# A change to a kernel

A Trainium2 kernel in raw Bass. Each change is traced through the code before it is run; then its result is given, and at the end why.

## The inputs

From the reference program:

~~~python
kernel_name = 'mk_adaln_d2_jaxref_r8_933ce2'
~~~

The reference program's inputs, by name, type and shape:

~~~text
L0_attn_hidden_states: float32 [1, 1024, 256]
L0_attn_q_a_w: float32 [192, 256]
L0_attn_q_a_ln_w: float32 [192]
L0_attn_q_b_w: float32 [3072, 192]
L0_attn_kv_a_w: float32 [1088, 256]
L0_attn_kv_a_ln_w: float32 [64]
L0_attn_kv_b_w: float32 [4096, 64]
L0_attn_o_w: float32 [256, 2048]
L0_attn_sp_q_w: float32 [256, 256]
L0_attn_sp_k_w: float32 [256, 256]
L0_attn_sp_v_w: float32 [256, 256]
L0_attn_sp_o_w: float32 [256, 256]
L0_attn_gate_w: float32 [2, 256]
L0_attn_gate_b: float32 [2]
L0_ffn_Wg: float32 [8, 256, 256]
L0_ffn_Wu: float32 [8, 256, 256]
L0_ffn_Wd: float32 [8, 256, 256]
L0_ffn_Wr: float32 [256, 8]
L0_ffn_temperature: float32 [1]
L0_c: float32 [1, 256]
L0_wmod: float32 [256, 1536]
L1_attn_Wq: float32 [256, 256]
L1_attn_bq: float32 [256]
L1_attn_Wk: float32 [256, 256]
L1_attn_bk: float32 [256]
L1_attn_Wv: float32 [256, 256]
L1_attn_bv: float32 [256]
L1_attn_Wo: float32 [256, 256]
L1_attn_bo: float32 [256]
L1_ffn_shared_w1: float32 [2, 256, 176]
L1_ffn_shared_b1: float32 [2, 176]
L1_ffn_shared_w2: float32 [2, 176, 256]
L1_ffn_shared_b2: float32 [2, 256]
L1_ffn_routed_w1: float32 [16, 256, 176]
L1_ffn_routed_b1: float32 [16, 176]
L1_ffn_routed_w2: float32 [16, 176, 256]
L1_ffn_routed_b2: float32 [16, 256]
L1_ffn_centroids: float32 [16, 256]
L1_ffn_bias: float32 [16]
L1_c: float32 [1, 256]
L1_wmod: float32 [256, 1536]
~~~

## The kernel

This version passes the check below. Parts that the changes do not touch are left out, as marked.

~~~python
import math
import numpy as np
import concourse.bass as bass
from concourse import mybir
F32 = mybir.dt.float32
F32R = mybir.dt.float32r
BF16 = mybir.dt.bfloat16
ALU = mybir.AluOpType
ACT = mybir.ActivationFunctionType
AX = mybir.AxisListType.X
T, D, NT = 1024, 256, 8
H = 16
NE0, NE1, NS1, FF1 = 8, 16, 2, 176
NF = 25
NEG = -1e30
SC0 = 192.0 ** -0.5
G_LO = float(np.float32(0.5 - np.log(4.0 / 3.0)))
G_C = float(np.float32(1.0 / np.e))
def pair_half(l, w):
    quad, half = (w // 4, w // 2 % 2) if l == 0 else (w // 2 % 4, w // 8)
    return 2 * quad + w % 2, half
# ... lines 22 to 30 stand in the diff
        count[step[0]] = count.get(step[0], 0) + 1
        number[step] = count[step[0]]
    return number
def max_steps():
    return [(a, j, kh, 512) for a in range(2) for j in range(4) for kh in range(2)]
def attention_order(lag, at_begin, at_step, evac):
# ... lines 37 to 49 left out
    for u in range(nu):
# ... lines 51 to 55 left out
        for k in range(nk):
# ... lines 57 to 63 left out
            for _ in range(due_now // 2):
                order.append(todo.pop(0))
                due_now -= 1
            order.append(("st", u, a, kt))
# ... lines 68 to 70 left out
            for _ in range(due_now):
# ... lines 72 to 102 left out
def pattern_order():
    lead = 6
    maxima = [("max", w, j, kh) for w in range(16) for j in range(4) for kh in range(2)]
# ... lines 106 to 108 left out
    def one_max():
        n = 128 - len(maxima)
        order.append(maxima.pop(0))
# ... lines 112 to 115 left out
    for n in range(16 + lead):
# ... lines 117 to 119 left out
        for _ in range(2 if n < 4 else 1):
# ... lines 121 to 123 left out
    for s in range(128):
        u, kt, pr = s // 16, s % 16 // 2, s % 2
        order.append(("st", u, pr, kt))
# ... lines 127 to 131 left out
        if maxima:
            one_max()
            if not maxima:
# ... lines 135 to 139 left out
        if pr == 1:
# ... lines 141 to 147 left out
def experts_order():
# ... lines 149 to 152 left out
        for half in range(2):
            for m in range(2):
                order.append(("up", x, half, m))
                order += [("down", x - 1, 4 * half + 2 * m + i) for i in range(2)]
# ... lines 157 to 163 stand in the diff
        order.append(maxima.pop(0))
        w, n = order[-1][1], len(pair_max(1, order[-1][1]))
        left = sum(m[1] == w for m in maxima)
# ... lines 167 to 175 left out
    for s, (w, pr, kt) in enumerate(steps):
        order.append(("st", w // 2, pr, kt))
        if s == 1:
            order.append(("clear",))
        while maxima and done < lead + s + 1 + min(s, 32) // 4:
            one_max()
# ... lines 182 to 188 stand in the diff
        order.extend(b[1] for b in behind if b[0] == s)
    order.extend(b[1] for b in sorted(behind) if b[0] >= len(steps))
    return order
# ... lines 192 to 200 left out
FIRST = (R0, R1, R2, Q0, Q1, R3)
def program(nc, a, out):
    def sem(name):
        return nc.alloc_semaphore(name)
# ... lines 205 to 207 left out
    def sb(name, shape, dt, at=None):
        if at is None:
            at = base[0]
            base[0] += size_of(shape, dt)
        return nc.alloc_sbuf_tensor_at(name, list(shape), dt, offset=at)
    class Region:
        def __init__(self, at):
            self.at = at
        def sb(self, name, shape, dt):
            t = nc.alloc_sbuf_tensor_at(name, list(shape), dt, offset=self.at)
            self.at += size_of(shape, dt)
            assert self.at <= 229344, (name, self.at)
            return t
    wide = [nc.alloc_psum_tensor(f"bank{2 * i}", [128, 2, 512], F32) for i in range(2)]
    bank = [wide[i // 2][:, i % 2, :] for i in range(4)] + [nc.alloc_psum_tensor(f"bank{i}", [128, 512], F32)[:] for i in range(4, 8)]
    x = sb("x", [128, NT, D], F32)
    hT = sb("hT", [128, 2, T], F32)
    HTP = base[0]
    hTh = sb("hTh", [128, 2, T], F32R)
    hTl = sb("hTl", [128, 2, T], F32R)
    idf = sb("idf", [128, 128], F32)
    idr = sb("idr", [128, 128], F32R)
    ones1 = sb("ones1", [128, 64], F32)
    idb = sb("idb", [128, 128], BF16)
    maskq = sb("maskq", [128, 128], BF16)
    maskk = sb("maskk", [128, 128], BF16)
    dmask = sb("dmask", [11, 4, 128], F32)
    esum4 = sb("esum4", [128, 68], F32)
    nm = sb("nm", [128, 2, 8], F32)
    rcp4 = sb("rcp4", [128, 2, 16], F32)
    ones3 = sb("ones3", [128, 128], F32)
    tri = sb("tri", [128, 16, 16], F32)
    modc = sb("modc", [128, 2, 12], F32)
    gab = sb("gab", [128, 4, D], F32)
    HN = base[0]
    hn = sb("hn", [128, 2, D], F32)
# ... lines 244 to 247 left out
    mp = sb("mp", [128, 3, 2, 4, 2], F32)
    mcat = sb("mcat", [128, 2, 2, 11], F32)
    mbf = sb("mbf", [128, 2, 4], BF16)
    cc = sb("cc", [128, 2, 2], F32)
    sc_ = sb("sc_", [128, 2, 2], F32)
    rcp = sb("rcp", [128, 2, 4], F32)
    PHASE = base[0]
    A = Region(PHASE)
    KV = A.at
    cosT = A.sb("cosT", [128, T], F32)
    sinT = A.sb("sinT", [128, T], F32)
    W0A = A.at
    w0a = A.sb("w0a", [128, 2, 258], F32)
    WSP = A.at
    wsp = A.sb("wsp", [128, 4, 2, 256], F32)
    WKPE = A.at
# ... lines 264 to 269 left out
    MP = Region(A.at)
    L = Region(A.at)
    A.at += 6144
    LNW = A.at
    lnw = A.sb("lnw", [128, 256], F32)
    qmTa = A.sb("qmTa", [128, T], F32)
    qmTb = A.sb("qmTb", [128, T], F32)
    kvT = A.sb("kvT", [128, T], F32)
# ... lines 278 to 280 left out
    pctx = sb("pctx", [128, NT, D], F32, at=HTP)
    raw = sb("raw", [128, NT, 256], F32, at=HTP + 4 * NT * D)
    OTa = [sb(f"OTa{i}", [128, 512], F32, at=HTP + 4 * NT * D + 2048 * i) for i in range(2)]
    S0 = A.at
    PB = Region(S0 + 64 * 1024)
    Pb = [PB.sb(f"Pb{i}", [128, 512], F32) for i in range(9)]
    PBE = PB.at
    vx = PB.sb("vx", [128, NT, 16 * 17], F32)
    qst2 = sb("qstr", [128, 8, T], F32R, at=S0)
    kst2 = sb("kstr", [128, 8, T], F32R, at=S0 + 32 * 1024)
    PJ = Region(S0 + 64 * 1024)
    stg2 = [sb(f"stgr{i}", [128, 2, T], F32R, at=PJ.at + 8 * 1024 * i) for i in range(2)]
# ... lines 293 to 306 left out
    mc = [sb("mc0", [128, 4, 128], F32R, at=HN), L.sb("mc1", [128, 4, 128], F32R)]
    Pbp = Pb[:9] + [sb(f"Pb{i}", [128, 512], F32, at=HTP + 12 * 1024 + 2048 * (i - 12)) for i in (12, 13)]
    S2 = Region(S0)
    QKh, QKl = [[None] * 4, [None] * 4], [[None] * 4, [None] * 4]
    for QK, part in ((QKh, "h"), (QKl, "l")):
        for i2 in range(2):
            for n in range(2):
                for i in (2 * i2, 2 * i2 + 1):
                    QK[n][i] = S2.sb(f"qk{n}{part}{i}", [128, T], F32R)
    M0 = Region(WSP)
    t12 = M0.sb("t12", [128, 2, 512], F32)
    Rt = M0.sb("Rt", [128, 512], F32)
    hn1 = sb("hn1", [128, 4, D], F32, at=WSP)
    M1 = Region(W0A)
    mrow = [M1.sb(f"mrow{i}", [128, 512], BF16) for i in range(2)]
    M1 = Region(LNW)
# ... lines 323 to 325 left out
    M2 = Region(PBE - 2048)
    OTm = [M2.sb(f"OTm{i}", [128, 512], F32) for i in range(2)]
    Pbm = Pb[:8] + [M2.sb(f"Pb{i}", [128, 512], F32) for i in range(9, 12)]
    assert M2.at <= PBE + 8 * 1088
    Ps = [MP.sb(f"Ps{i}", [128, 512], F32) for i in range(3)] + [sb("Ps3", [128, 512], F32, at=HN)]
    cT0 = sb("cT0", [128, 4, 2, 128], F32, at=HTP + 12 * 1024)
    cT = sb("cT1", [128, 4, 2, 128], F32, at=S0)
    cTt = sb("cTt1", [128, 4, D], F32, at=S0 + 4096)
    F = Region(PHASE)
    G = Region(S0)
# ... lines 336 to 338 left out
    G = Region(S0 + 32 * 1024)
# ... lines 340 to 342 left out
    G = Region(S0 + 16 * 1024)
# ... lines 344 to 346 left out
    G = Region(S0 + 48 * 1024)
# ... lines 348 to 350 left out
    gt1 = G.sb("gt1", [128, 2, 256], F32)
    acc0 = F.sb("acc0", [128, NT, D], F32)
    w1a = F.sb("w1a", [128, 4, 2, 256], F32)
# ... lines 354 to 360 stand in the diff
    assert F.at <= S0
    E = Region(S0 + 16 * 1024)
    cen = E.sb("cen", [128, 2, 16], F32)
# ... lines 364 to 371 left out
    g3 = E.sb("g3", [128, T], BF16)
    gT = E.sb("gT", [18, T], F32)
# ... lines 374 to 380 left out
    h1h = [E.sb(f"h1h{i}", [128, T], F32R) for i in range(2)]
    h1l = [E.sb(f"h1l{i}", [128, T], F32R) for i in range(2)]
    fin = E.sb("fin", [128, 2, 512], F32)
    scratch = [nc.dram_tensor("scratch", (512, 2, T), F32, kind="Internal").ap(),
               nc.dram_tensor("scratch1", (512, 2, T), F32, kind="Internal").ap()]
# ... lines 386 to 486 left out
    def act_hT(e, n, half):
# ... lines 488 to 490 left out
        for k in range(2):
            e.activation(hT[:, k, cs], turn_bank(n, half, k)[:], ACT.Identity, bias=modc[:, layer, s0 + k:s0 + k + 1],
                         scale=modc[:, layer, s0 + 2 + k:s0 + 3 + k]).then_inc(hT_ok, 1)
# ... lines 494 to 561 left out
    def sp_stack2(e, l, g):
# ... lines 563 to 567 left out
        for n, (st, parts) in enumerate(((qst2, (0, 1, 0)), (kst2, (0, 0, 1)))):
            for par in range(2):
                rows = scratch[l][n * 256 + 32 * p0:n * 256 + 32 * p1, :, :].rearrange(
                    "(p a d) c t -> a c d p t", a=2, d=16)
                for row, part in zip((0, 16, 48), parts):
                    row += 64 * par
                    e.dma_start(st[row:row + 16, p0:p1, :].bitcast(F32), rows[par, part]).then_inc(stacked[g], 16)
    def pool_stack2(e, l, hps):
        n = (hps.start, 8 + 2 * hps.start)[l]
        for par in range(2):
            r, top = (slice(64 * par + 32, 64 * par + 32 + rows) for rows in (16, 2))
            for st, value in ((qst2, 1.0 * l), (kst2, 1.0 - l)):
                e.memset(st[r, hps, :].bitcast(F32), value).then_inc(ones2, 1)
                n += 1
                e.wait_ge(ones2, n)
                if l:
                    e.memset(st[top, hps, :].bitcast(F32), 1.0 - value).then_inc(ones2, 1)
# ... lines 585 to 606 left out
    def pool_vx_ones(e, l):
        e.memset(vx[:].rearrange("p i (h c) -> p (i h) c", c=17)[:, :, 16:17], 1.0).then_inc(vx_one, 1)
    d_w2, d_k, d_w3, d_w4, d_cs = sem("d_w2"), sem("d_k"), [sem("d_w30"), sem("d_w31")], sem("d_w4"), sem("d_cs")
# ... lines 610 to 641 left out
    def dve_scales(e, step):
        if step == 0:
# ... lines 644 to 646 left out
            e.tensor_tensor(gw_[:], gw_[:], gsb[:].unsqueeze(1).to_broadcast([128, NT, 2]), ALU.add).then_inc(gat_v, 1)
            e.wait_ge(gat_v, 1)
            e.tensor_reduce(gm_[:], gw_[:], AX, ALU.max).then_inc(gat_v, 1)
# ... lines 650 to 655 left out
        else:
            e.wait_ge(gat_s, 1)
            e.tensor_reduce(gm_[:], gw_[:], AX, ALU.add).then_inc(gat_v, 1)
# ... lines 659 to 661 left out
            e.tensor_tensor(gat[:], gw_[:], gm_[:].unsqueeze(2).to_broadcast([128, NT, 2]), ALU.mult).then_inc(gat_v, 1)
    def act_scales(e):
# ... lines 664 to 666 left out
        e.activation(gw_[:], gw_[:], ACT.Exp).then_inc(gat_s, 1)
    def pool_latents(e):
# ... lines 669 to 674 left out
        e.tensor_tensor(kvx[:], raw[:, :, 192:256], rq[:, :, 1:2].to_broadcast([128, NT, 64]), ALU.mult).then_inc(kvx_ok, 1)
        for i in range(NT):
# ... lines 677 to 680 left out
            e.tensor_tensor(qkv[:, z, 192:320].rearrange("p (a c) -> p a c", a=2),
                            raw[:, i, 192:256].unsqueeze(1).to_broadcast([128, 2, 64]),
                            rq[:, i, 1:2].unsqueeze(2).to_broadcast([128, 2, 64]), ALU.mult).then_inc(qkv_ok, 1)
# ... lines 684 to 707 left out
    def pe_fold(e, step):
# ... lines 709 to 727 left out
        else:
            rows, _, h0, c0 = fold_rows(g - 4)
# ... lines 730 to 738 left out
    def act_fold(e, step):
# ... lines 740 to 745 left out
        else:
            rows, dst, h0, _ = fold_rows(g - 4)
# ... lines 748 to 751 left out
    PATTERN, MAIN, CAUSAL = pattern_order(), main_order(), causal_order()
    NO_M = numbered(MAIN)
    def tile_table(order, banks_at):
        out, had, n = {}, {}, 0
        for s in order:
            if s[0] == "st":
                banks = banks_at(s[1])
                b = banks[n % len(banks)]
                out[s] = (n, b, had.get(b))
                had[b] = n
                n += 1
        return out
    def max_table(order, banks):
        out, had, n = {}, {}, 0
        for s in order:
            if s[0] == "max":
                b = banks[n % len(banks)]
                out[s] = (b, had.get(b))
                had[b] = n
# ... lines 771 to 787 left out
    neg_ok, st_mm, exp_ok, pv_mm, ot_ok = ([sem(f"{n}16"), sem(f"{n}m")] for n in (
        "neg_ok", "st_mm", "exp_ok", "pv_mm", "ot_ok"))
    mx_mm, mp_ok, tr_mm, b6_ok, neg_v, ev_v, clear_ok, mcat_ok = (sem(n) for n in (
        "mx_mm", "mp_ok", "tr_mm", "b6_ok", "neg_v", "ev_v", "clear_ok", "mcat_ok"))
    def dve_neg(e, u, last):
        dst, low = mcat[:, u % 2, :, 3:7], mcat[:, u % 2, :, 7:11]
        e.wait_ge(mp_ok, last)
        e.tensor_reduce(dst, mp[:, u % 3, :, :, :], AX, ALU.max, negate=True).then_inc(neg_v, 1)
# ... lines 796 to 806 left out
    def masked_row(e, o, h):
        return e.tensor_tensor(
            o.rearrange("p (j c) -> p j c", j=4),
            bank[6][0:11, 128 * h:128 * h + 128].unsqueeze(1).to_broadcast([11, 4, 128]), dmask[:], ALU.mult)
    rp_mm, rp_sw, rp_cos, rp_sin, rp_sum, rp_hi, rp_lo, lt_mm, lt_hi, lt_lo, key_hi, key_lo = (sem(n) for n in (
# ... lines 812 to 817 stand in the diff
        slot_, turn_ = 1, 0
        if l_ == 0:
            slot_free = [None, None]
# ... lines 821 to 825 left out
        for s_ in order_:
            if s_[0] in ("max", "evac"):
                slot_ = 1 if s_[0] == "evac" and s_[1] >= 6 and l_ == 0 else 1 - slot_
                RING[l_][s_] = (rings_, slot_, slot_free[slot_])
                rings_ += 1
                slot_free[slot_] = (ring_ok, rings_)
            elif s_[0] == "shift" and s_[1] < 2:
                slot_ = 1 - slot_
                SHIFT[l_][s_[1]] = (2 * slot_, slot_free[slot_])
                slot_free[slot_] = (sh_ok, 16 * l_ + s_[1] + 1)
            elif s_[0] in ("shift", "st"):
                for a_ in range(2 if s_[0] == "st" else 1):
                    b_ = (4, 5, 7)[turn_ % 3]
                    turn_ += 1
                    if s_[0] == "st":
                        TILEP[l_][s_[1:] + (a_,)] = (tiles_, b_, tile_free[b_])
                        tiles_ += 1
                        tile_free[b_] = (exp_ok[0], tiles_)
                    else:
                        SHIFT[l_][s_[1]] = (b_, tile_free[b_])
                        tile_free[b_] = (sh_ok, 16 * l_ + s_[1] + 1)
            elif s_[0] == "product" and s_[2] == 0:
                b_ = (4, 5, 7)[turn_ % 3]
                turn_ += 1
                BANK_P0[s_[1]] = (b_, tile_free[b_])
# ... lines 851 to 858 stand in the diff
        if free is not None:
            e.wait_ge(*free)
        return slot
    def pe_maxp(e, l, s):
# ... lines 863 to 896 stand in the diff
            e.wait_ge(mc_ok, 2 * l + w + 1)
        else:
            e.wait_ge(sh_mm, 16 * l + w - 1)
# ... lines 900 to 910 left out
    def act_shift(e, l, w):
        b, _ = SHIFT[l][w]
        hp, half = pair_half(l, w)
        e.wait_ge(sh_mm, 16 * l + w + 1)
        e.activation(qst2[32:34, hp, cols(half)], bank[b][32:34, :], ACT.Copy)
        e.activation(qst2[96:98, hp, cols(half)], bank[b][96:98, :], ACT.Copy).then_inc(sh_ok, 1)
    def tile_queries(l, half, kt):
        q0 = 512 * half if l == 0 else max(128 * kt, 512 * half)
        return q0, 512 * (half + 1) - q0
    def pe_stp(e, l, s):
# ... lines 921 to 927 stand in the diff
            n, b, free = TILEP[l][u, pr, kt, a]
            e.wait_ge(*free)
# ... lines 930 to 942 stand in the diff
        half = pair_half(l, 2 * u + pr)[1]
        c = tile_queries(l, half, kt)[1]
        for a in range(2):
# ... lines 946 to 976 stand in the diff
        if kt != pair_keys(l, 2 * u) - 1:
            return
        e.wait_ge(pv_mm[0], PVNO[l][u, kt])
# ... lines 980 to 984 left out
    def pe_evacp(e, l, u):
        e.wait_ge(ot_ok[0], 8 * l + u + 1)
        slot = pe_ring(e, l, ("evac", u))
        for j in range(4):
            last = e.matmul(wide[slot][:, 0, 68 * j:68 * j + 68], OTa[u % 2][:, 128 * j:128 * j + 128], esum4[:],
                            start=True, stop=True)
        last.then_inc(ring_mm, 1)
    def dve_evacp(e, l, u):
        hp, half = pair_half(l, 2 * u)
        r, slot, _ = RING[l]["evac", u]
        v = wide[slot][:, 0, 0:272].rearrange("p (j a c) -> p j a c", j=4, a=4)
        d = rcp4[:, u % 2, :].rearrange("p (j a) -> p j a", j=4)
        js = slice(4 * half, 4 * half + 4)
        e.wait_ge(ring_mm, r + 1)
        e.reciprocal(d, v[:, :, :, 16]).then_inc(ev_v, 1)
        if l == 0:
            e.wait_ge(ev_v, 2 * u + 1)
            e.wait_ge(gat_v, 6)
            e.tensor_tensor(d, d, gat[:, js, 1:2].to_broadcast([128, 4, 4]), ALU.mult).then_inc(ev_v, 1)
        e.wait_ge(ev_v, 2 * u + 2 if l == 0 else 16 + u + 1)
        out_ = (pctx, octx)[l][:, js, 32 * hp:32 * hp + 64].rearrange("p j (a c) -> p j a c", a=4)
        e.tensor_tensor(out_, v[:, :, :, 0:16], d.unsqueeze(3).to_broadcast([128, 4, 4, 16]), ALU.mult).then_inc(ring_ok, 1)
# ... lines 1007 to 1020 left out
    def pe_keys_free(e, p):
        if p == 0:
            e.wait_ge(st_mm[0], 128)
        elif p == 1:
            e.wait_ge(st_mm[0], 256)
        else:
            e.wait_ge(st_mm[1], 32 * (p - 1))
# ... lines 1028 to 1051 left out
    def pe_prep(e, p, i):
        for part, what in PREP[i]:
# ... lines 1054 to 1058 left out
            elif p == 1:
                e.wait_ge(exp_ok[0], 256)
# ... lines 1061 to 1073 left out
    def act_first(e, k):
        part = FIRST[k]
        e.wait_ge(rp_mm if part[0] == "rope" else lt_mm, part[1] + 1)
        if k:
            had = FIRST[k - 1]
            if had[0] == "rope":
                e.wait_ge(rp_cos, had[1] + 1)
                e.wait_ge(d_sw, 64 * (had[1] + 1))
            else:
                e.wait_ge(lt_lo, had[1] + 1)
# ... lines 1084 to 1206 left out
    TILEM = tile_table(MAIN, lambda u: (2, 3))
    TILE_ATM = {v[0]: s for s, v in TILEM.items()}
# ... lines 1209 to 1211 left out
    MAXM = max_table([("max", 0, *s) for s in max_steps()] + [s for s in MAIN if s[0] == "max"], (0, 1))
    MAXNO = {s: n + 1 for n, s in enumerate(MAXM)}
    LASTM = {s[1]: n for s, n in MAXNO.items()}
    NPBM = 11
    sums = {}
    for s_ in MAIN:
        if s_[0] == "st" and s_[3] > 0:
            sums[s_] = len(sums) + 1
# ... lines 1220 to 1222 left out
    def pool_rows(e):
        e.wait_ge(raw_mm, NT)
        e.wait_ge(lnw_ok, NT)
        for m in mrow:
            e.memset(m[:], 0.0).then_inc(rows_ok, 1)
        e.memset(onesr[:], 0.0).then_inc(rows_ok, 1)
        e.wait_ge(d_k, 112)
        e.wait_ge(rows_ok, 5)
        e.tensor_copy(onesr[0:11, :], ones3[0:11, :]).then_inc(rows_ok, 1)
    def sum_of(s):
        return sums["st", s[1], s[2], max(s[3], 1)]
    def tiles_of(h):
        i = 2 * ((h // 2) % 2) + h % 2
        return QKh[0][i], QKl[0][i], QKh[1][i], QKl[1][i]
    def pe_maxm(e, s):
        _, u, hd, j, kh, c = s
        b, before = MAXM[s]
        p = u // 2
        if (hd, j, kh) == (0, 0, 0):
# ... lines 1242 to 1245 left out
        qh, _, kh_, _ = tiles_of(2 * p + hd)
        qi = 4 * (u % 2) + j
        e.matmul(bank[b][:, 0:c], qh[:, qi * 128:(qi + 1) * 128], kh_[:, kh * 512:kh * 512 + c],
                 start=True, stop=True).then_inc(mx_mm, 1)
    def dve_maxm(e, s):
        _, u, hd, j, kh, c = s
        b, _ = MAXM[s]
        e.wait_ge(mx_mm, MAXNO[s])
        e.tensor_reduce(mp[:, u % 3, hd, j, kh:kh + 1], bank[b][:, 0:c], AX, ALU.max).then_inc(mp_ok, 1)
    def dve_rowm(e, u):
# ... lines 1256 to 1258 left out
        else:
            e.wait_ge(st_mm[1], 16 * (u - 1))
        masked_row(e, mrow[u % 2 * 2][0:11, :], 0)
        masked_row(e, mrow[u % 2 * 2 + 1][0:11, :], 1).then_inc(b6_ok, 1)
    def pe_stm(e, s):
        _, u, hd, kt = s
        n, b, before = TILEM[s]
        half, p = u % 2, u // 2
# ... lines 1267 to 1273 left out
        e.wait_ge(*((exp_ok[1], before + 1) if before is not None else ring_free[1]))
        qh, ql, kh, kl = tiles_of(2 * p + hd)
        ks, qs, o = slice(kt * 128, kt * 128 + 128), cols(half), bank[b][:]
        e.matmul(o, kh[:, ks], qh[:, qs], start=True, stop=False)
        e.matmul(o, kh[:, ks], ql[:, qs], start=False, stop=False)
        e.matmul(o, kl[:, ks], qh[:, qs], start=False, stop=False)
        e.matmul(o, onesr[:], mrow[u % 2 * 2 + hd][:], start=False, stop=True).then_inc(st_mm[1], 1)
    def act_expm(e, s):
        n, b, _ = TILEM[s]
        e.wait_ge(st_mm[1], n + 1)
        if n >= NPBM:
            had = TILE_ATM[n - NPBM]
            e.wait_ge(pv_mm[1], PVM[had[1], had[2:]])
            e.wait_ge(sum_ok, sum_of(had))
        else:
            e.wait_ge(pv_mm[0], 64)
        e.activation(Pbm[n % NPBM][:], bank[b][:], ACT.Exp, scale=SC0).then_inc(exp_ok[1], 1)
    def pool_sum(e, s):
        _, u, hd, kt = s
# ... lines 1293 to 1296 left out
        e.wait_ge(exp_ok[1], n + 1)
# ... lines 1298 to 1301 left out
        else:
            e.wait_ge(sum_ok, sums["st", u, hd, kt - 1])
            first = Ps[z][:]
        e.tensor_tensor(Ps[z][:], first, Pbm[n % NPBM][:], ALU.add).then_inc(sum_ok, 1)
    def pe_pvm(e, s):
        _, u, ready = s
        half = u % 2
        b = 4 + half
        if ready[0] == (0, 0):
            if u >= 2:
                e.wait_ge(b6_ok, B6M["project", u - 2, 1] + 1)
            else:
                e.wait_ge(exp_ok[0], 256)
        e.wait_ge(exp_ok[1], TILEM["st", u, *ready[-1]][0] + 1)
        for hd, kt in ready:
# ... lines 1317 to 1320 left out
    def act_otm(e, s):
        _, u, ready = s
        half = u % 2
# ... lines 1324 to 1329 left out
    def pe_den(e, u):
# ... lines 1331 to 1333 left out
        e.wait_ge(sum_ok, sums["st", u, 1, NT - 1])
# ... lines 1335 to 1340 left out
    def dve_recip(e, u):
# ... lines 1342 to 1348 left out
        e.tensor_tensor(r, r, gat[:, 4 * (u % 2):4 * (u % 2) + 4, 0:1].to_broadcast([128, 4, 2]), ALU.mult).then_inc(rec_ok, 1)
    def pe_project_out(e, s):
        _, u, q = s
# ... lines 1352 to 1362 left out
    def dve_add_out(e, s):
        _, u, q = s
# ... lines 1365 to 1378 left out
    def pool_scale(e):
# ... lines 1380 to 1382 left out
        e.tensor_tensor(mo[:], mo[:], gab[:, 0, :].unsqueeze(1).to_broadcast([128, 8, 256]), ALU.mult).then_inc(sc_ok, 1)
        e.wait_ge(d_wv, 16)
        w = wsp[:, 3, :, :]
        e.tensor_tensor(w, w, gab[:, 0, :].unsqueeze(1).to_broadcast([128, 2, 256]), ALU.mult).then_inc(sc_ok, 1)
        e.wait_ge(sc_ok, 2)
    def pe_ctx(e, i):
        e.wait_ge(b6_ok, B6M["ctx", i])
        if i == 0:
            e.wait_ge(ring_ok, RING[0]["evac", 7][0] + 1)
# ... lines 1392 to 1462 left out
    wuh, wul, wdh, wdl, up_mm, sg_ok, hf_ok, hh_ok, hl_ok, dn_mm, a0_ok, a0_g, a0_x = (sem(n) for n in (
# ... lines 1464 to 1508 left out
    def act_gating0_a(e):
        e.wait_ge(g0, 1)
        e.activation(Z[0], Z[0], ACT.Exp).then_inc(g0, 1)
        e.wait_ge(g0, 9)
        e.activation(Z[3], Z[1], ACT.Exp, scale=-1.0 / 0.1).then_inc(g0, 1)
    def act_gating0_b(e):
        e.activation(Z[4], Z[1], ACT.Exp, scale=-1.0 / 0.3).then_inc(g0, 1)
    def dve_gating0_b(e):
# ... lines 1517 to 1523 left out
        e.tensor_reduce(small[0], V[2], AX, ALU.add).then_inc(g0, 1)
# ... lines 1525 to 1539 left out
        e.tensor_reduce(Z[5], big.rearrange("p i j k -> p (i j) k"), AX, ALU.add).then_inc(g0, 1)
        e.wait_ge(g0, 19)
        e.scalar_tensor_tensor(out=Z[4], in0=Z[5], scalar=2.0, in1=Z[4], op0=ALU.is_lt, op1=ALU.mult).then_inc(g0, 1)
    def dve_gating0_c(e):
        e.wait_ge(g0, 20)
        e.tensor_reduce(small[1], V[4], AX, ALU.add).then_inc(g0, 1)
# ... lines 1546 to 1559 left out
        e.tensor_reduce(small[2], V[2], AX, ALU.add).then_inc(g0, 1)
# ... lines 1561 to 1578 left out
    def act_split_down(e, x_):
        z = x_ % 2
        if x_ >= 2:
            e.wait_ge(dn_mm, 8 * (x_ - 1))
# ... lines 1583 to 1612 left out
    def act_up0(e, x_, half, m):
# ... lines 1614 to 1620 left out
        if x_ >= 2:
            e.wait_ge(dn_mm, 8 * (x_ - 1))
# ... lines 1623 to 1635 left out
    def pe_down0(e, x_, i):
# ... lines 1637 to 1656 left out
        last.then_inc(dn_mm, 1)
    def dve_down0(e, x_, i):
# ... lines 1659 to 1661 left out
        e.wait_ge(dn_mm, n + 1)
# ... lines 1663 to 1769 left out
    def act_gating1(e):
        e.wait_ge(lg1_mm, 1)
        e.activation(sgf[0], bank[6][:, 0:128], ACT.Exp, scale=-1.0).then_inc(g1, 1)
    def dve_gating1(e):
        def after(n):
            e.wait_ge(g1, n)
        wide = [128, NT, 16]
# ... lines 1777 to 1782 left out
        e.tensor_tensor(sgv[0], sgv[0], bib[:].unsqueeze(1).to_broadcast(wide), ALU.add).then_inc(g1, 1)
# ... lines 1784 to 1792 left out
        e.tensor_reduce(ngt[:], sgv[1], AX, ALU.add).then_inc(g1, 1)
# ... lines 1794 to 1802 left out
        e.tensor_tensor(padded[1][:, :, 8:24], padded[0][:, :, 7:23],
                        ngt[:].unsqueeze(2).to_broadcast(wide), ALU.add).then_inc(g1, 1)
# ... lines 1805 to 1812 left out
        e.tensor_reduce(sd[:], sgv[0], AX, ALU.add).then_inc(g1, 1)
# ... lines 1814 to 1819 left out
        e.tensor_tensor(gc[:, :, 0:16], sgv[0], sd[:].unsqueeze(2).to_broadcast(wide), ALU.mult).then_inc(g1, 1)
# ... lines 1821 to 1845 left out
        for half in range(2):
# ... lines 1847 to 1853 left out
        for half in range(2):
# ... lines 1855 to 1944 left out
        for f, half in ready:
# ... lines 1946 to 1960 left out
    def dve_finish(e):
        for j in range(4):
            g = gab[:, 3, :].unsqueeze(1).to_broadcast([128, 2, 256])
# ... lines 1964 to 1977 left out
    def tensor(e):
# ... lines 1979 to 1981 left out
        for half in range(2):
# ... lines 1983 to 1999 left out
        for s in PATTERN:
# ... lines 2001 to 2006 left out
            elif s[0] == "st":
                pe_stp(e, 0, s)
            elif s[0] == "pv":
                pe_pvp(e, 0, s)
            elif s[0] == "evac":
                if s[1] == 0:
                    e.wait_ge(d_k, 112)
                pe_evacp(e, 0, s[1])
            elif s[0] == "fold":
                pe_fold(e, s[1])
            elif s[0] == "project":
                pe_project(e, 0, s[1], s[2])
# ... lines 2019 to 2024 left out
        for s in MAIN:
# ... lines 2026 to 2031 left out
            elif s[0] == "st":
# ... lines 2033 to 2049 left out
        for half in range(2):
# ... lines 2051 to 2057 left out
        for s in CAUSAL:
# ... lines 2059 to 2062 left out
            elif s[0] == "st":
# ... lines 2064 to 2071 left out
        for half in range(2):
# ... lines 2073 to 2076 left out
    def vector(e):
        dve_spread(e, 0)
        for half in range(2):
            dve_stats(e, 0, half)
            dve_rs(e, 0, half)
        for half in range(2):
# ... lines 2083 to 2108 left out
        for s in MAIN:
# ... lines 2110 to 2132 left out
            elif s[0] == "keys":
# ... lines 2134 to 2145 left out
            for half in range(2):
                dve_project2(e, 1, blk, half)
        for i in range(NT):
# ... lines 2149 to 2154 stand in the diff
            elif s[0] == "neg":
                dve_negp(e, 1, s[1])
            elif s[0] == "project":
# ... lines 2158 to 2179 left out
    def scalar(e):
# ... lines 2181 to 2184 left out
        for half in range(2):
# ... lines 2186 to 2189 left out
        for half in range(2):
# ... lines 2191 to 2197 left out
        for s in PATTERN:
            if s[0] == "st":
# ... lines 2200 to 2233 left out
        for half in range(2):
# ... lines 2235 to 2239 left out
        for s in CAUSAL:
            if s[0] == "st":
# ... lines 2242 to 2251 left out
        for half in range(2):
            act_hT(e, 3, half)
        act_experts1(e)
    def gpsimd(e):
        pool_rest(e)
        pool_stack2(e, 0, slice(0, 4))
# ... lines 2258 to 2265 left out
        pool_stack2(e, 0, slice(4, 8))
# ... lines 2267 to 2269 left out
        for s in MAIN:
            if s[0] == "st":
# ... lines 2272 to 2274 left out
        pool_experts0(e)
        e.wait_ge(a0_x, NT)
        pool_vx_ones(e, 1)
        pool_mc(e, 1)
        pool_stack2(e, 1, slice(0, 4))
        pool_stack2(e, 1, slice(4, 8))
        pool_out_projection(e)
        for f in range(NF):
            pool_split1(e, f)
    def sync(e):
        e.dma_start(idf[:], a["idf"]).then_inc(d_c, 16)
        e.dma_start(cc[:], a["cc"]).then_inc(d_c, 16)
# ... lines 2287 to 2294 left out
        e.dma_start(lnw[:, 0:192], a["q_ln"].partition_broadcast(128)).then_inc(d_w2, 16)
        e.dma_start(lnw[:, 192:256], a["kv_ln"].partition_broadcast(128)).then_inc(d_w2, 16)
        e.dma_start(gsb[:], a["gate_b"].partition_broadcast(128)).then_inc(d_w2, 16)
        e.dma_start(wsp[:, 2:4, :, :], a["wsp0"][:, 2:4, :, :]).then_inc(d_wv, 16)
        e.dma_start(qbn[:], a["qbn"]).then_inc(d_w3[1], 16)
        e.dma_start(kvbk[:], a["kvbk"]).then_inc(d_w3[1], 16)
        for d, n in ((idb, "idb"), (maskq, "maskq"), (maskk, "maskk"), (dmask, "dmask"), (tri, "tri"),
                     (esum4, "esum4"), (ones3, "ones3")):
            e.dma_start(d[:], a[n]).then_inc(d_k, 16)
        sp_scratch2(e, 0, 0)
        sp_scratch2(e, 0, 1)
        sp_stack2(e, 0, 0)
        sp_stack2(e, 0, 1)
# ... lines 2308 to 2318 left out
        e.wait_ge(st_mm[1], 16 * 14)
# ... lines 2320 to 2326 left out
        e.dma_start(w1a[:], a["w1a"]).then_inc(d_w1a, 16)
        e.dma_start(bcol[:], a["bqk"]).then_inc(d_w1a, 16)
        e.dma_start(bvb[:], a["bv"].partition_broadcast(128)).then_inc(d_w1a, 16)
        e.dma_start(bob[:], a["bo"].partition_broadcast(128)).then_inc(d_w1a, 16)
        for x_ in range(2, 8):
            sp_expert0(e, x_)
        sp_scratch2(e, 1, 0)
        sp_scratch2(e, 1, 1)
        sp_stack2(e, 1, 0)
        sp_stack2(e, 1, 1)
        sp_scratch2(e, 1, 2)
        sp_scratch2(e, 1, 3)
# ... lines 2339 to 2354 left out
def bits(x):
    u = np.ascontiguousarray(x, np.float32).view(np.uint32)
    return ((u + 0x7FFF + ((u >> 16) & 1)) >> 16).astype(np.uint16)
def value_of(b):
    return (b.astype(np.uint32) << 16).view(np.float32)
def constants():
    c = {}
    eye = np.eye(128, dtype=np.float32)
    c["idf"] = eye
    c["idb"] = bits(eye)
    q, k = np.arange(128)[:, None], np.arange(128)[None, :]
    c["maskq"] = bits(np.where(k > q, NEG, 0.0))
    c["maskk"] = np.ascontiguousarray(c["maskq"].T)
    dm = np.zeros((11, 4, 128), np.float32)
    dm[0:3] = 1.0
    for j in range(4):
        dm[3 + j, j] = 1.0
        dm[7 + j, j] = 1.0
    c["dmask"] = dm
    c["esum4"] = np.zeros((128, 68), np.float32)
    for g in range(4):
        c["esum4"][32 * g:32 * g + 17, 17 * g:17 * g + 17] = np.eye(17)
    c["ones3"] = np.ones((128, 128), np.float32)
    c["ones3"][0:3] = 0.0
    j = np.arange(16)
    c["tri"] = np.broadcast_to((j[None, :] < j[:, None]).astype(np.float32), (128, 16, 16)).copy()
    inv = (np.float32(1.0) / np.power(np.float32(10000.0), np.arange(0, 64, 2, dtype=np.float32) / np.float32(64)))
    fr = np.outer(np.arange(T, dtype=np.float32), inv.astype(np.float32)).astype(np.float32)
    cos, sin = np.cos(fr).T.astype(np.float32), np.sin(fr).T.astype(np.float32)
# ... lines 2384 to 2386 left out
    slopes = np.array([start * start ** i for i in range(H)], np.float32)
    al = (slopes[:, None] * (np.arange(T, dtype=np.float32) - np.float32(T - 1))[None, :]) * np.float32(4)
    c["krow"] = np.zeros((2, 3, 8, T), np.float32)
    r = al.astype(np.float32)
    for i in range(3):
        part = value_of(bits(r))
        c["krow"][:, i] = part.reshape(8, 2, T).transpose(1, 0, 2)
        r = r - part
    sel = np.zeros((128, NF * 128), np.float32)
# ... lines 2396 to 2404 left out
def layout(i):
    def rows2(w):
        return np.ascontiguousarray(w.reshape(2, 128, -1).transpose(1, 0, 2))
# ... lines 2408 to 2410 left out
    d["cc"] = np.ascontiguousarray(np.stack([i["L0_c"][0], i["L1_c"][0]], 0).reshape(2, 2, 128).transpose(2, 0, 1))
    d["wmod0"], d["wmod1"] = rows2(i["L0_wmod"]), rows2(i["L1_wmod"])
    kva = i["L0_attn_kv_a_w"]
    d["w0a"] = rows2(cat(i["L0_attn_q_a_w"], kva[:64], i["L0_attn_gate_w"]).T)
    d["q_ln"], d["kv_ln"], d["gate_b"] = i["L0_attn_q_a_ln_w"], i["L0_attn_kv_a_ln_w"], i["L0_attn_gate_b"]
    kpe = kva[64:].reshape(8, 2, 64, 256)[:, ::-1].reshape(1024, 256).T
    d["wkpe"] = np.ascontiguousarray(kpe.reshape(2, 128, 8, 128).transpose(1, 0, 2, 3))
    qb = i["L0_attn_q_b_w"].reshape(16, 192, 192)
    qpe = qb[:, 128:, :].reshape(8, 2, 64, 192)[:, ::-1].reshape(8, 128, 192).transpose(2, 0, 1)
    d["wqpa"], d["wqpb"] = np.ascontiguousarray(qpe[:128]), cat(qpe[128:], np.zeros_like(qpe[128:]))
    d["qbn"] = np.ascontiguousarray(qb[:, :128, :].transpose(1, 0, 2))
    kvb = i["L0_attn_kv_b_w"].reshape(16, 256, 64)
    d["kvbk"] = np.ascontiguousarray(kvb[:, :128].transpose(1, 0, 2))
    d["kvbv"] = np.ascontiguousarray(kvb[:, 128:].transpose(1, 0, 2))
    d["owT"] = np.ascontiguousarray(i["L0_attn_o_w"].reshape(256, 16, 128).transpose(2, 1, 0))
# ... lines 2426 to 2461 left out
~~~

## The check

Each version is built for the chip and then run in the instruction-level simulator with its race detector on. The run must end, and the outputs must be finite and agree with the reference within bounds. A version can fail by a data race, a semaphore race, a deadlock, NaN or inf, wrong values, a read of memory that it has not written, or a refusal by the build. The simulator fills memory that was never written with NaN and refuses most reads of bytes that still belong to an earlier tile.

## Change 1, to the kernel above

~~~diff
--- before.py
+++ after.py
@@ -22,9 +22,9 @@
 def pair_keys(l, w):
     return NT if l == 0 else 4 * pair_half(l, w)[1] + 4
 def pair_max(l, w):
-    half = pair_half(l, w)[1]
-    return [(j, kh, min(512, keys - 512 * kh)) for j in range(4) for keys in (T if l == 0 else (4 * half + j + 1) * 128,)
-            for kh in range(2) if keys > 512 * kh]
+    if l == 0:
+        return [(j, kh) for j in range(4) for kh in range(2)]
+    return [(0, 0)] + [(j, 1) for j in range(1, 4)] + [(j, 2) for j in range(4) if pair_half(1, w)[1]]
 def numbered(order):
     count, number = {}, {}
     for step in order:
@@ -157,7 +157,7 @@
     return order + [("down", 7, i) for i in range(NT)]
 def causal_order():
     lead, steps = 14, [(2 * u, pr, kt) for u in range(8) for kt in range(pair_keys(1, 2 * u)) for pr in range(2)]
-    maxima = [("max", w, j, kh) for w in range(16) for j, kh, _ in pair_max(1, w)]
+    maxima = [("max", w, j, kh) for w in range(16) for j, kh in pair_max(1, w)]
     beside = [("project", b, h) for b in (2, 3) for h in range(2)]
     order, behind, done = [], [], 0
     def one_max():
@@ -182,7 +182,7 @@
             done += 1
             if not maxima:
                 order.append(("shift", 15))
-        if pr == 1:
+        if pr == 1 and kt % 2:
             behind.append((s + 3, ("pv", w // 2, kt)))
             if kt == pair_keys(1, w) - 1:
                 behind.append((s + 6, ("evac", w // 2)))
@@ -354,7 +354,11 @@
     bcol = F.sb("bcol", [128, 4], F32)
     bvb = F.sb("bvb", [128, 256], F32)
     bob = F.sb("bob", [128, 256], F32)
-    octx = sb("octx", [128, NT, D], F32, at=F.at)
+    J = Region(F.at)
+    octx = J.sb("octx", [128, NT, D], F32)
+    mp1 = J.sb("mp1", [128, 3, 2, 4, 3], F32)
+    Pbc = Pb[:9] + [J.sb(f"Pbc{i}", [128, 512], F32) for i in range(9)]
+    assert J.at <= S0
     hf = F.sb("hf", [128, 2, 512], F32)
     hh = [F.sb(f"hh{i}", [128, 2, T], F32R) for i in range(2)]
     hl = [F.sb(f"hl{i}", [128, 2, T], F32R) for i in range(2)]
@@ -812,6 +816,7 @@
         "rp_mm", "rp_sw", "rp_cos", "rp_sin", "rp_sum", "rp_hi", "rp_lo", "lt_mm", "lt_hi", "lt_lo", "key_hi", "key_lo"))
     ring_mm, ring_ok, sh_mm, sh_ok, nm_ok, mc_ok, pc_ok, d_sw, half_ok = (sem(n) for n in (
         "ring_mm", "ring_ok", "sh_mm", "sh_ok", "nm_ok", "mc_ok", "pc_ok", "d_sw", "half_ok"))
+    mp1_ok = sem("mp1_ok")
     RING, TILEP, SHIFT, PVNO, BANK_P0 = [{}, {}], [{}, {}], [{}, {}], [{}, {}], {}
     tiles_, rings_, pvs_ = 0, 0, 0
     for l_, order_ in enumerate((PATTERN, CAUSAL)):
@@ -851,8 +856,9 @@
                 tile_free[b_] = (pc_ok, s_[1] + 1)
             elif s_[0] == "pv":
                 pvs_ += 1
-                PVNO[l_][s_[1:]] = pvs_
-    NPBP = 11
+                for kt_ in ((s_[2],), (s_[2] - 1, s_[2]))[l_]:
+                    PVNO[l_][s_[1], kt_] = pvs_
+    PBR = (Pbp, Pbc)
     TILE0, RING0 = (0, len(TILEP[0])), (0, len(RING[0]))
     def pe_ring(e, l, s):
         _, slot, free = RING[l][s]
@@ -863,34 +869,45 @@
         _, w, j, kh = s
         hp, half = pair_half(l, w)
         qi = 4 * half + j
-        c = dict((m[:2], m[2]) for m in pair_max(l, w))[j, kh]
-        masked = l == 1 and kh == half
         if (j, kh) == (0, 0):
             e.wait_ge(stacked[min(hp // 2, 2)], STACKED * (l + 1))
             e.wait_ge(ones2, (4 if hp < 4 else 8) if l == 0 else 8 + (8 if hp < 4 else 16))
             if l:
                 e.wait_ge(bias_ok[hp // 4], 32)
         slot = pe_ring(e, l, s)
-        for a in range(2):
-            r = slice(64 * a, 64 * a + 64)
-            last = e.matmul(wide[slot][:, a, 0:c], qst2[r, hp, qi * 128:qi * 128 + 128],
-                            kst2[r, hp, kh * 512:kh * 512 + c], start=True, stop=True)
-        if masked:
+        if l == 0:
+            parts = [(0, qi, 512 * kh, 512)]
+        elif kh == 0:
+            parts = [(128 * i, 4 * half + i, 512 * half + 128 * i, 128) for i in range(4)]
+        else:
+            parts = [(0, qi, 512 * half, 128 * j)] if kh == 1 else [(0, qi, 0, 512)]
+        for o, q, k0, c in parts:
             for a in range(2):
-                last = e.matmul(wide[slot][:, a, c - 128:c], idb[:], maskq[:], start=False, stop=True,
+                r = slice(64 * a, 64 * a + 64)
+                last = e.matmul(wide[slot][:, a, o:o + c], qst2[r, hp, q * 128:q * 128 + 128], kst2[r, hp, k0:k0 + c],
+                                start=(o == 0), stop=True, skip_group_check=(len(parts) > 1))
+        if len(parts) > 1:
+            for a in range(2):
+                last = e.matmul(wide[slot][:, a, :].rearrange("p (j c) -> p j c", j=4), idb[:],
+                                maskq[:].unsqueeze(1).to_broadcast([128, 4, 128]), start=False, stop=True,
                                 skip_group_check=True)
         last.then_inc(ring_mm, 1)
     def dve_maxp(e, l, s):
         _, w, j, kh = s
-        c = dict((m[:2], m[2]) for m in pair_max(l, w))[j, kh]
         r, slot, _ = RING[l][s]
         e.wait_ge(ring_mm, r + 1)
-        e.tensor_reduce(mp[:, w % 3, :, j, kh], wide[slot][:, :, 0:c], AX, ALU.max).then_inc(ring_ok, 1)
+        if l == 0:
+            last = e.tensor_reduce(mp[:, w % 3, :, j, kh], wide[slot][:], AX, ALU.max)
+        elif kh == 0:
+            last = e.tensor_reduce(mp1[:, w % 3, :, :, 0], wide[slot][:].rearrange("p a (j c) -> p a j c", j=4), AX, ALU.max)
+        else:
+            last = e.tensor_reduce(mp1[:, w % 3, :, j, kh], wide[slot][:, :, 0:128 * j if kh == 1 else 512], AX, ALU.max)
+        last.then_inc(ring_ok, 1)
     def dve_negp(e, l, w):
         n, m = nm[:, w % 2, :].rearrange("p (a j) -> p j a", a=2), mc[w % 2][:].rearrange("p j (a c) -> p j a c", a=2)
-        j, kh, _ = pair_max(l, w)[-1]
+        j, kh = pair_max(l, w)[-1]
         e.wait_ge(ring_ok, RING[l]["max", w, j, kh][0] + 1)
-        e.tensor_reduce(nm[:, w % 2, :].rearrange("p (a j) -> p a j", a=2), mp[:, w % 3, :, :, 0:kh + 1], AX, ALU.max,
+        e.tensor_reduce(nm[:, w % 2, :].rearrange("p (a j) -> p a j", a=2), (mp, mp1)[l][:, w % 3, :, :, 0:kh + 1], AX, ALU.max,
                         negate=True).then_inc(nm_ok, 1)
         e.wait_ge(nm_ok, 32 * l + 2 * w + 1)
         if w < 2:
@@ -921,7 +938,7 @@
         _, u, pr, kt = s
         hp, half = pair_half(l, 2 * u + pr)
         q0, c = tile_queries(l, half, kt)
-        masked = l == 1 and kt >= 4 * half
+        on_diagonal = l == 1 and kt >= 4 * half
         if kt == 0:
             e.wait_ge(sh_ok, 16 * l + 2 * u + pr + 1)
         for a in range(2):
@@ -930,13 +947,11 @@
             r = slice(64 * a, 64 * a + 64)
             last = e.matmul(bank[b][:, 0:c], kst2[r, hp, kt * 128:kt * 128 + 128], qst2[r, hp, q0:q0 + c],
                             start=True, stop=True)
-            if not masked:
+            if not on_diagonal:
                 last.then_inc(st_mm[0], 1)
-        if masked:
-            for a in range(2):
-                b = TILEP[l][u, pr, kt, a][1]
-                e.matmul(bank[b][:, 0:128], idb[:], maskk[:], start=False, stop=True,
-                         skip_group_check=True).then_inc(st_mm[0], 1)
+        for a in range(2 if on_diagonal else 0):
+            b = TILEP[l][u, pr, kt, a][1]
+            e.matmul(bank[b][:, 0:128], idb[:], maskk[:], start=False, stop=True, skip_group_check=True).then_inc(st_mm[0], 1)
     TILE_ATP = {v[0]: (l_, s_) for l_ in range(2) for s_, v in TILEP[l_].items()}
     def act_expp(e, l, s):
         _, u, pr, kt = s
@@ -946,31 +961,35 @@
             n, b, _ = TILEP[l][s[1:] + (a,)]
             i = n - TILE0[l]
             e.wait_ge(st_mm[0], n + 1)
-            if i >= NPBP:
-                had = TILE_ATP[n - NPBP][1]
+            if i >= len(PBR[l]):
+                had = TILE_ATP[n - len(PBR[l])][1]
                 e.wait_ge(pv_mm[0], PVNO[l][had[0], had[2]])
             elif i in (0, 4):
                 e.wait_ge(so[i // 4], 32 * l + 32)
             elif i == 9 and l == 0:
                 e.wait_ge(qkv_ok, NT)
-            e.activation(Pbp[i % NPBP][:, 0:c], bank[b][:, 0:c], ACT.Exp, scale=0.25).then_inc(exp_ok[0], 1)
+            e.activation(PBR[l][i % len(PBR[l])][:, 0:c], bank[b][:, 0:c], ACT.Exp, scale=0.25).then_inc(exp_ok[0], 1)
     def pe_pvp(e, l, s):
         _, u, kt = s
         half = pair_half(l, 2 * u)[1]
-        q0, c = tile_queries(l, half, kt)
-        if kt == 0:
+        kts = ((kt,), (kt - 1, kt))[l]
+        if kts[0] == 0:
             if u:
                 e.wait_ge(ot_ok[0], 8 * l + u)
             else:
                 e.wait_ge(clear_ok, l + 1)
                 e.wait_ge(vx_one, 2 * l + 1)
                 e.wait_ge(v_ok, 8 * l + NT)
-        e.wait_ge(exp_ok[0], TILEP[l][u, 1, kt, 1][0] + 1)
-        for a in range(4):
-            hp = pair_half(l, 2 * u + a // 2)[0]
-            h, i = 2 * hp + a % 2, TILEP[l][u, a // 2, kt, a % 2][0] - TILE0[l]
-            last = e.matmul(bank[6][32 * a:32 * a + 17, 512 - c:512], vx[:, kt, h * 17:h * 17 + 17], Pbp[i % NPBP][:, 0:c],
-                            start=(kt == 0), stop=(kt == pair_keys(l, 2 * u) - 1), skip_group_check=True)
+        n = TILEP[l][u, 1, kt, 1][0]
+        e.wait_ge(exp_ok[0], n + 1)
+        for t in kts:
+            c = tile_queries(l, half, t)[1]
+            for a in range(4):
+                hp = pair_half(l, 2 * u + a // 2)[0]
+                h, i = 2 * hp + a % 2, TILEP[l][u, a // 2, t, a % 2][0] - TILE0[l]
+                last = e.matmul(bank[6][32 * a:32 * a + 17, 512 - c:512], vx[:, t, h * 17:h * 17 + 17],
+                                PBR[l][i % len(PBR[l])][:, 0:c],
+                                start=(t == 0), stop=(t == pair_keys(l, 2 * u) - 1), skip_group_check=True)
         last.then_inc(pv_mm[0], 1)
     def act_otp(e, l, s):
         _, u, kt = s
@@ -2149,6 +2168,8 @@
             e.wait_ge(v_mm, 8 + i + 1)
             e.tensor_tensor(value_columns(i), head_columns(bank[6 + i % 2][:, 0:256]), head_columns(bvb[:]),
                             ALU.add).then_inc(v_ok, 1)
+        e.memset(mp1[:], NEG).then_inc(mp1_ok, 1)
+        e.wait_ge(mp1_ok, 1)
         for s in CAUSAL:
             if s[0] == "max":
                 dve_maxp(e, 1, s)
~~~

### Trace

1. Hunks in order.
 - `pair_max`: two-tuples. Layer 1 becomes (0,0), then (1..3,1), then (0..3,2) for half 1.
 - `causal_order`: unpacks two-tuples. "pv" is issued only when `kt % 2`.
 - SBUF: `J` at `F.at` holds `octx`, new `mp1` and nine `Pbc` tiles.
 - New semaphore `mp1_ok`. `PVNO` gets two keys per layer-1 pv. `NPBP` gives way to `PBR`.
 - `pe_maxp`, `dve_maxp`, `dve_negp`: packed diagonal blocks in the `wide` banks, maxima into `mp1`.
 - `pe_stp`: a rename and a reshaped loop.
 - `act_expp`, `pe_pvp`: ring of 11 or 18 buffers, two key tiles per layer-1 pv.
 - `vector`: memset of `mp1` to NEG before CAUSAL.

2. Counts in `pair_max(1, w)`. Old half 0: keys 128, 256, 384, 512 give one entry per j, 4. Old half 1: keys 640 to 1024 give two per j, 8. New half 0: 1+3 = 4. New half 1: 1+3+4 = 8. The total stays 8·4+8·8 = 96, so `len(pair_max(...))` and the counts of `ring_mm` and `ring_ok` do not move. Both producer and consumer look up `RING[l][s]` with the new keys.

3. Coverage of keys. For query block `qi = 4*half + j`, the diagonal block starts at 512·half+128j: part i=j of (0,0). Earlier keys of the same half: kh=1, `k0 = 512*half`, width 128·j. Keys 0..511 for half 1: kh=2, width 512. With half 1, j=2: 768..895, 512..767 and 0..511, together 0..895. That equals (4+2+1)·128 = 896. For j=0, kh=1 would have width 0 and is rightly not issued.

4. Does the packed group lose its written bits? Per a, the matmuls at o=0, 128, 256, 384 go to `wide[slot][:, a, ...]`, one bank per a. Only o=0 has `start=(o == 0)`. By the Trainium skill's PSUM page, that clears the bank's bits for the written quadrants, and a write without the flag overwrites where the bit is clear and sets it. M is 128, so all four quadrants are cleared. The three later blocks overwrite clear columns. The mask matmul then finds all 512 columns set and adds. A start on o=128 would have spoiled the mask on block 0; the condition excludes it. For kh 1 and 2, o is 0, so a fresh start is made.

5. Mask operand: out `[128, 4, 128]`, lhsT `idb`, moving `maskq` with a zero-step middle dim, 512 columns of bf16 into fp32 PSUM. That is one bank and a readable pattern. `maskq` holds NEG where k > q, the same for each diagonal block. Row tiles: a=0 uses rows 0..63 on one bank, a=1 rows 64..127 on the other, so the two distinct row tiles never share a bank. The mask matmul spans all rows, thus includes the rows of the writer before it in its bank. The increment is on the last matmul, and MATMULs complete in program order.

6. `dve_maxp`: (0,0) input `[128, 2, 4, 128]`, output `mp1[:, w%3, :, :, 0]` `[128, 2, 4]`. kh=1: input `[128, 2, 128*j]`, j at least 1. kh=2: 512. Only one PSUM tensor is read. Layer 0 reads 512 columns, its former c.

7. Unwritten cells of `mp1`? `dve_negp` reads `0:kh+1`, where the last entry is (3,1) for half 0 and (3,2) for half 1. Cells kh=0 for all j come from (0,0); kh=1 for j 1..3; kh=2 for all j when half is 1. Cell (j=0, kh=1) is never reduced, but holds NEG from `e.memset(mp1[:], NEG)`. A half-0 w does not read kh=2, so a stale value from w-3 is not taken. NEG never wins against a diagonal maximum that includes key = query. The memset precedes all reduces, with `e.wait_ge(mp1_ok, 1)` between. `negp` waits for the last `ring_ok`, and evac and max increments all come from the Vector queue.

8. Space: `octx` 8192, `mp1` 3·2·4·3·4 = 288, nine tiles 18432; J ends at F.at+26912. `hf` 4096 + `hh` 16384 + `hl` 16384 = 36864 from the same origin, and `assert F.at <= S0` already holds. The new assertion therefore holds.

9. What do the new bytes replace? `mp1` at +8192 lies in `hh[0]` (+4096..12288); `Pbc` tiles at +8480..26912 lie in `hh` and `hl`. The last readers are the layer-0 down matmuls. The memset comes after `e.wait_ge(v_mm, 8 + i + 1)` with i=7: a layer-1 matmul later on the tensor queue than the downs. The Scalar write of `Pbc[9]` waits `st_mm[0]`, later still. Because MATMULs complete in order, the `hh`/`hl` reads are over. Their elementwise writers are upstream of those reads.

10. Older region A under J. From PHASE, F.at is 8192+8192+32+1024+1024 = 18464, which is also WKPE (8192+2080+8192). Live in layer 1 from that region is `mc1`, allocated in L. Does it fall in 26944..45376? L starts after `wkpe` and whatever omitted lines 264 to 269 add, and omitted lines may place other L tiles. The address cannot be formed. It stays an uncertainty, not a finding. Loads into this range during CAUSAL, if any, are also on omitted lines.

11. The pv pairing. `pair_keys` is 4 or 8, so the last kt is odd, and `evac` remains inside the branch. Step (kt=1, pr=1) has s=3, so pv (0,1) is issued after s=6, after `clear` at s=1. `kts = (0, 1)`, `kts[0] == 0` brings the `clear_ok`, `vx_one`, `v_ok` waits. `exp_ok` for tile [u,1,kt,1] is the greatest of the eight, and Scalar is FIFO. t=0 writes 512 columns with start in four separate quadrants; t=1 in half 0 writes 128..511 onto them. kt=3 stops in half 0, kt=7 in half 1. The pair (2,3) has widths 256 and 128 in half 0.

12. Semaphore: one increment per pv, `pvs_` once per order entry, both kt keys mapped to it. Totals go from 64+48 to 64+24. `e.wait_ge(pv_mm[0], 64)` in main attention concerns layer 0 only. `e.wait_ge(pv_mm[0], PVNO[l][u, kt])` with the last kt reads an existing key. A hard-coded later total is not printed.

13. Deadlock through the ring? Tile i ≥ 18 at step s reuses step s-9. The worst producer is kt even, pr=0, step s': its pair closes at s'+3 and is issued after s'+6, hence after s-3, already in the order before st s. With 11 buffers the reuse would be of step about s-5, whose pv would come after s+1: the larger ring is what makes pairing work. PE at st s waits exp of at most step s-1, which needs a pv issued by s-4. The crossing from u to u+1 adds `ot_ok`; the pv of u's last pair precedes it by at least four steps. No cycle.

14. First-use guards: i 0 and 4 wait `so` for the staging under Pb0..7, kept for layer 1. i=9 in layer 1 is guarded as in step 9. Layer 0 keeps `Pbp`, length 9+2 = 11, equal to the old NPBP. `pe_stp` issues the same matmuls and increments as before.

15. Weighing. No printed line gives a fault. The riskiest new access is the write of `Pbc[9]` and `mp1` over `hh`/`hl`, closed by the `st_mm[0]` and `v_mm` waits with in-order matmul completion; the second is the never-reduced cell of `mp1`, closed by the memset. The remaining doubt is the unseen address of `mc1`. The forecast is a pass.

Verdict before the run: it passes the check (chance of passing: 82 in 100).

### Result

The version passed the check. It also gave the right result on a Trainium2 chip.

## Why change 1 passed

A near version was refused by the build:

~~~text
AssertionError: tensor_tensor on nc.gpsimd: min with in0 dt.float32, in1 dt.float32 and out dt.float32 has no Pool-engine datapath: with a floating-point out the Pool engine runs only pow, or add, subtract and mult on floating-point inputs (neuron-cc: NCC_IBIR766 "the Pool engine only supports pow/add/subtract/mult for float TensorTensor", or NCC_IXCG966 / NCC_IXCG083 when in0 is a 32- or 64-bit integer); use nc.vector.tensor_tensor
  line 2492, in kernel: program(nc, aps, o)
  line 2384, in program: block.gpsimd(gpsimd)
  line 2311, in gpsimd: pool_keep(e, s)
  line 976, in pool_keep: e.tensor_tensor(t, t, keep[:], ALU.min).then_inc(keep_ok, 1)
~~~

From that version to this one (the hunks that bear on the fault; 10 others are left out):

~~~diff
--- before.py
+++ after.py
@@ -886,5 +886,5 @@
                 r = slice(64 * a, 64 * a + 64)
                 last = e.matmul(wide[slot][:, a, o:o + c], qst2[r, hp, q * 128:q * 128 + 128], kst2[r, hp, k0:k0 + c],
-                                start=True, stop=True)
+                                start=(o == 0), stop=True, skip_group_check=(len(parts) > 1))
         if len(parts) > 1:
             for a in range(2):
@@ -939,4 +939,5 @@
         hp, half = pair_half(l, 2 * u + pr)
         q0, c = tile_queries(l, half, kt)
+        on_diagonal = l == 1 and kt >= 4 * half
         if kt == 0:
             e.wait_ge(sh_ok, 16 * l + 2 * u + pr + 1)
@@ -945,6 +946,11 @@
             e.wait_ge(*free)
             r = slice(64 * a, 64 * a + 64)
-            e.matmul(bank[b][:, 0:c], kst2[r, hp, kt * 128:kt * 128 + 128], qst2[r, hp, q0:q0 + c],
-                     start=True, stop=True).then_inc(st_mm[0], 1)
+            last = e.matmul(bank[b][:, 0:c], kst2[r, hp, kt * 128:kt * 128 + 128], qst2[r, hp, q0:q0 + c],
+                            start=True, stop=True)
+            if not on_diagonal:
+                last.then_inc(st_mm[0], 1)
+        for a in range(2 if on_diagonal else 0):
+            b = TILEP[l][u, pr, kt, a][1]
+            e.matmul(bank[b][:, 0:128], idb[:], maskk[:], start=False, stop=True, skip_group_check=True).then_inc(st_mm[0], 1)
     TILE_ATP = {v[0]: (l_, s_) for l_ in range(2) for s_, v in TILEP[l_].items()}
     def act_expp(e, l, s):
@@ -964,15 +970,4 @@
                 e.wait_ge(qkv_ok, NT)
             e.activation(PBR[l][i % len(PBR[l])][:, 0:c], bank[b][:, 0:c], ACT.Exp, scale=0.25).then_inc(exp_ok[0], 1)
-    MASKED = {v[0]: n for n, v in enumerate(v for s_, v in TILEP[1].items() if s_[2] >= 4 * pair_half(1, 2 * s_[0])[1])}
-    def pool_keep(e, s):
-        _, u, pr, kt = s
-        for a in range(2):
-            n = TILEP[1][s[1:] + (a,)][0]
-            if n in MASKED:
-                t = Pbc[(n - TILE0[1]) % len(Pbc)][:, 0:128]
-                if not MASKED[n]:
-                    e.wait_ge(d_keep, 16)
-                e.wait_ge(exp_ok[0], n + 1)
-                e.tensor_tensor(t, t, keep[:], ALU.min).then_inc(keep_ok, 1)
     def pe_pvp(e, l, s):
         _, u, kt = s
~~~

The easiest place to break is the packed diagonal in `pe_maxp`: four 128-column matmuls share a bank, then `maskq` is added with `start=False`. By the skill page on PSUM, a starting matmul clears the written bits of the whole bank in its quadrants. `start=(o == 0)` clears once, so the mask adds to all 512 columns.

The near version had `start=True` there. Block 3 would have kept its bits, while blocks 0 to 2 would have been overwritten by the mask. Not run: the build stopped earlier.

Its message names `pool_keep`: `e.tensor_tensor(t, t, keep[:], ALU.min)` on float32. The message's rule is that with a floating-point output the Pool engine runs only pow, or add, subtract and mult on floating-point inputs. That version masked exponentials afterwards on Pool. This one puts the mask before the exponential: `pe_stp` adds `maskk` through `idb` with `start=False` onto a bank its own `start=True` matmul just filled. In diagonal tiles it withholds `st_mm[0]` until the mask matmul, so `act_expp` cannot read an unmasked tile and no Pool step is needed.

The other new parts also hold. The memset covers the unreduced `mp1` cell. The 18 buffers let a tile be reused nine steps later, while its paired pv is issued at most six steps after its score step.

The trace in hindsight. The forecast was right. Step 4 decided it, with step 7 for the `mp1` cell and step 13 for the ring. Recounted: 96 maxima, 26912 bytes against 36864, 24 layer-1 pv increments, and reuse at s-9 with the pv issued after s-3. Step 14 passed over the mask in `pe_stp` as unchanged, without saying that the increment sits on the mask matmul. Step 9 rested on left-out lines for the order of the layer-1 value matmuls after the downs. Step 10 left the address of `mc1` open, and step 12 a possible later fixed total; the pass reports no race or hang from either.

To carry over. When several matmuls are packed into one PSUM bank on the same quadrants and a mask is then accumulated over them, check that only the first has the start flag. When a mask moves between engines, check that the new engine has that operation for floating-point data.
